# A change to a kernel

A Trainium2 kernel in raw Bass. Each change is traced through the code before it is run; then its result is given, and at the end why.

## The inputs

From the reference program:

~~~python
kernel_name = 'mk_adj_preln_d2_adj_64_445e79'
_drawn_inputs = setup_inputs
def setup_inputs(seed: int = 0):
    np.random.seed(seed)
    _w = jnp.asarray
    def _rec_inputs():
        import jax
        import jax.numpy as jnp
        _gk = jax.random.key(seed)
        x = -0.006082 + 1.001 * jax.random.normal(jax.random.fold_in(_gk, 1), (8192, 64), jnp.float32)
        _w = (1.0 + jnp.arange(8192, dtype=jnp.float32)) ** -0.5
        _w = _w / _w.mean()
        _pij = jnp.clip(0.000488281 * _w[:, None] * _w[None, :], 0.0, 1.0)
        _a = jax.random.uniform(jax.random.fold_in(_gk, 2), (8192, 8192)) < _pij
        adj = _a.astype(jnp.int32)
        return x, adj
    x, adj = _rec_inputs()
    def _L0_gnn_setup():
        import jax, jax.numpy as jnp
        import numpy as np
        ALPHA = 0.2
        NEG_INF = -9000000000000000.0
        key = jax.random.key(seed)
        k1, k2, k3, k4 = jax.random.split(key, 4)
        N, F_IN, F_OUT = (1024, 64, 64)
        h = jax.random.normal(k1, (N, F_IN), dtype=jnp.float32)
        adj = jax.random.randint(k2, (N, N), 0, 2, dtype=jnp.int32)
        lim_W = 1.414 * np.sqrt(6.0 / (F_IN + F_OUT))
        W = jax.random.uniform(k3, (F_IN, F_OUT), minval=-lim_W, maxval=lim_W, dtype=jnp.float32)
        lim_a = 1.414 * np.sqrt(6.0 / (2 * F_OUT + 1))
        a = jax.random.uniform(k4, (2 * F_OUT, 1), minval=-lim_a, maxval=lim_a, dtype=jnp.float32)
        return {'h': h, 'adj': adj, 'W': W, 'a': a}
    _L0_gnn_all = _L0_gnn_setup()
    _L0_gnn_in = {k: v for k, v in _L0_gnn_all.items() if k in ('W', 'a', )}
    del _L0_gnn_all
    def _L1_gnn_setup():
        import jax, jax.numpy as jnp
        import numpy as np
        N = 8192
        F_IN = 64
        F_OUT = 64
        NEG_SLOPE = 0.01
        MASK_FILL = -1000000000000.0
        key = jax.random.key(seed)
        k1, k2, k3, k4 = jax.random.split(key, 4)
        x = jax.random.normal(k1, (N, F_IN), dtype=jnp.float32)
        adj_matrix = jax.random.randint(k2, (N, N), 0, 2, dtype=jnp.int32)
        W = jax.random.normal(k3, (F_IN, F_OUT), dtype=jnp.float32) * (1.0 / np.sqrt(F_IN))
        a = jax.random.normal(k4, (2 * F_IN, 1), dtype=jnp.float32) * (1.0 / np.sqrt(2 * F_IN))
        return {'x': x, 'adj_matrix': adj_matrix, 'W': W, 'a': a}
    _L1_gnn_all = _L1_gnn_setup()
    _L1_gnn_in = {k: v for k, v in _L1_gnn_all.items() if k in ('W', 'a', )}
    del _L1_gnn_all
    return {
        "x": x,
        "adj": adj,
        "L0_gnn_W": _L0_gnn_in["W"],
        "L0_gnn_a": _L0_gnn_in["a"],
        "L1_gnn_W": _L1_gnn_in["W"],
        "L1_gnn_a": _L1_gnn_in["a"],
    }
def setup_inputs(seed=0):
    import zlib
    import numpy as np
    out = dict(_drawn_inputs(seed))
    spreads = {}
    factors = {}
    for name, (base, spread) in spreads.items():
        noise = np.random.default_rng([zlib.crc32(name.encode()), seed]).standard_normal(out[name].shape)
        drawn = base * np.exp(spread * noise) if base else spread * noise
        out[name] = jnp.asarray(drawn.astype(out[name].dtype))
    for name, factor in factors.items():
        out[name] = (out[name] * factor).astype(out[name].dtype)
    return out
~~~

## The kernel

This version passes the check below. Parts that the changes do not touch are left out, as marked.

~~~python
from contextlib import ExitStack
from math import exp
import numpy as np
import concourse.bass as bass
from concourse import mybir
P = 128
BITS = 16
WORDS = P // BITS
CHUNK_BLOCKS = 8
CHUNK = CHUNK_BLOCKS * P
ADJ_SLOTS = 8
EARLY_SLOTS = 4
MASK_SLOTS = 4
SIGN_SLOTS = 4
EARLY_SIGNS = 2
EPS = 1e-5
LO = 2.0 ** 11
TOP = 2.0 ** 14
SHIFT = 32.0
TINY = 2.0 ** -61
NEAR_ZERO = 2.0 ** -60
TWO_TWICE = 0x4040
ALU = mybir.AluOpType
ACT = mybir.ActivationFunctionType
AX = mybir.AxisListType
BF16 = mybir.dt.bfloat16
FP16 = mybir.dt.float16
FP8 = mybir.dt.float8e4
F32 = mybir.dt.float32
I32 = mybir.dt.int32
U16 = mybir.dt.uint16
U32 = mybir.dt.uint32
def two_layer_graph_attention(nc, x, adj, W0, a0, W1, a1, identity_in, powers_in, out):
    N, F = x.shape
    TILES = N // P
    BLOCKS = N // P
    CHUNKS = N // CHUNK
    HALF_CHUNKS = CHUNKS // 2
    HB = BLOCKS // 2
    TW = BLOCKS * WORDS
    HW = TW // 2
    C1 = F + 1
    PARTS = (3, 2)
    COLS = [p * C1 for p in PARTS]
    NORM_PARTS = ((0, BLOCKS // 4), (BLOCKS // 4, 3 * BLOCKS // 4), (3 * BLOCKS // 4, BLOCKS))
    LAST = len(NORM_PARTS) - 1
    GROUP = 4
    GROUPS = BLOCKS // GROUP
    LAYERS = ((W0, a0, 0.2), (W1, a1, 0.01))
    x1 = nc.dram_tensor("x_after_layer0", (N, F), F32).ap()
    threshold_dram = [nc.dram_tensor(f"threshold{l}", (BLOCKS, P), F32).ap() for l in range(2)]
    with ExitStack() as ctx:
        def sb(name, shape, dt):
            return ctx.enter_context(nc.sbuf_tensor(name, shape, dt))
        def ps(name, shape, dt=F32):
            return ctx.enter_context(nc.psum_tensor(name, shape, dt))
        def sem(name):
            return ctx.enter_context(nc.semaphore(name))
        packed = sb("packed_adj", [P, TILES * TW], U16)
        steep_values = sb("steep_values", [P, BLOCKS, 3, C1], BF16)
        shallow_values = sb("shallow_values", [P, BLOCKS, 2, C1], FP16)
        values = [steep_values, shallow_values]
        thresholds = sb("thresholds", [P, N], F32)
        work = sb("work", [P, 2, BLOCKS, P], FP8)
        adj_in = sb("adj_in", [P, ADJ_SLOTS, CHUNK], I32)
        mask = sb("mask", [P, MASK_SLOTS, CHUNK], FP8)
# ... lines 67 to 70 left out
        identity = sb("identity", [P, P], F32)
# ... lines 72 to 74 left out
        scale_a = sb("scale_a", [P, TILES], F32)
        scale_c = sb("scale_c", [P, TILES], F32)
        mean_wh = sb("mean_wh", [P, F], F32)
        scale_c_lo = sb("scale_c_lo", [P, TILES], F32)
        sums = sb("sums", [P, sum(PARTS), C1], F32)
        total = sb("total", [P, C1], F32)
        e_small = sb("e_small", [P, 4], F32)
        e_mid = sb("e_mid", [P, 4, F], F32)
# ... lines 83 to 85 left out
        ts = adj_in[:, 0:EARLY_SLOTS, :].rearrange("p a b -> p (a b)").bitcast(F32).rearrange("p (b f) -> p b f", b=BLOCKS)
        hs = adj_in[:, EARLY_SLOTS:, :].rearrange("p a b -> p (a b)").bitcast(F32).rearrange("p (b f) -> p b f", b=BLOCKS)
        hT = sign[:, 0:2, :].rearrange("p a b -> p (a b)").bitcast(F32).rearrange("p (s c) -> p s c", c=P)
        small = mask[:].rearrange("p a b -> p (a b)").bitcast(F32)
        cols = small[:, 0:8 * BLOCKS].rearrange("p (a b) -> p a b", a=8)
# ... lines 91 to 94 left out
        ones = spare[:, 0:P]
        wpair = spare[:, P:P + 2 * (F + 2)].rearrange("p (a b) -> p a b", a=2)
        w_twice = spare[:, P + 2 * (F + 2):P + 2 * (F + 2) + F]
        a_cols = sb("a_cols", [F, 2], F32)
        one_col = sb("one_col", [P, 8], F32)
        top = sb("top", [1, 1], F32)
        h_sums = sb("h_sums", [P, GROUPS], F32)
        h_mean = sb("h_mean", [P, 1], F32)
        mean_lhs = sb("mean_lhs", [P, P], F32)
        acc = [ps("acc_steep", [P, 512]), ps("acc_shallow", [P, 512])]
# ... lines 105 to 118 left out
        thr_rows_ready = sem("thr_rows_ready")
        scaled = sem("scaled")
        steep_cut = sem("steep_cut")
        shallow_cut = sem("shallow_cut")
        thr_stored = sem("thr_stored")
        thr_loaded = [sem(f"thr_loaded{h}") for h in range(2)]
        step = sem("dve_step")
# ... lines 126 to 138 left out
        dmax_ready = sem("dmax_ready")
        dmax_turned = sem("dmax_turned")
        top_ready = sem("top_ready")
        top_spread = sem("top_spread")
        exp_args = sem("exp_args")
        factors_ready = sem("factors_ready")
        thr_ready = sem("thr_ready")
        thr_turned = sem("thr_turned")
        dT_ready = sem("dT_ready")
        values_ready = sem("values_ready")
        mask_ready = sem("mask_ready")
# ... lines 150 to 163 left out
        EPI_STEPS = 5
# ... lines 165 to 211 left out
        def _(pool):
            for l in range(2):
                src = x if l == 0 else x1
                dst = x1 if l == 0 else out
                def rows(k, first=False):
                    if not first:
                        pool.wait_ge(out_ready, l * TILES + k)
                    pool.nop(nofuse=True)
                    pool.dma_start(x_in[:], src[bass.ds(k * P, P), :]).then_inc(x_in_loaded, 16)
                    n = l * TILES + k
                    pool.wait_ge(epi, EPI_STEPS * (n + 1))
                    pool.nop(nofuse=True)
                    nc.gpsimd.tensor_scalar(e_mid[:, 1, :], e_mid[:, 0, :], 0.0, None, ALU.min).then_inc(neg_ready, 1)
                    nc.gpsimd.tensor_scalar(e_mid[:, 3, :], e_mid[:, 0, :], 0.0, -1.0, ALU.max, ALU.add
                                            ).then_inc(elu_step, 1)
                    pool.wait_ge(elu_step, 2 * n + 1)
                    pool.wait_ge(x_in_loaded, 16 * (n + 1))
                    pool.nop(nofuse=True)
                    nc.gpsimd.tensor_tensor(e_mid[:, 3, :], e_mid[:, 3, :], x_in[:], ALU.add).then_inc(elu_step, 1)
                    pool.wait_ge(elu_step, 2 * n + 2)
                    pool.wait_ge(exp_ready, n + 1)
                    if not (l == 0 and isinstance(k, int) and k == 0):
                        pool.wait_ge(out_stored, 16 * n)
                    pool.nop(nofuse=True)
                    nc.gpsimd.tensor_tensor(x_out[:], e_mid[:, 3, :], e_mid[:, 2, :], ALU.add).then_inc(out_ready, 1)
                    pool.wait_ge(out_ready, n + 1)
                    pool.nop(nofuse=True)
                    pool.dma_start(dst[bass.ds(k * P, P), :], x_out[:]).then_inc(out_stored, 16)
                if l == 1:
                    pool.wait_ge(out_stored, 16 * TILES)
                rows(0, first=(l == 0))
                with pool.Fori(1, TILES) as k:
                    rows(k)
            pool.wait_ge(out_stored, 16 * 2 * TILES)
        @block.scalar
        def _(act):
            for l, (_, _, slope) in enumerate(LAYERS):
# ... lines 249 to 268 left out
                nc.scalar.activation(cols[:, 5, :], cols[:, 5, :], ACT.Exp).then_inc(factors_ready, 1)
                def signs(k, c):
                    n = l * TILES * CHUNKS + k * CHUNKS + c
                    if not (l == 0 and isinstance(k, int) and n < SIGN_SLOTS):
                        act.wait_ge(chunk_packed, n - (SIGN_SLOTS - 1))
                    act.nop(nofuse=True)
                    nc.scalar.activation(sign[:, c % SIGN_SLOTS, :], thresholds[:, c * CHUNK:(c + 1) * CHUNK],
                                         ACT.Sign, bias=s_row[:, bass.ds(k, 1)]).then_inc(sign_ready, 1)
                for n, (to, src, cut) in enumerate((
                        (steep_values[:, :, 0, 0:F], hs, steep_cut), (shallow_values[:, :, 0, 0:F], ts, shallow_cut),
                        (steep_values[:, :, 1, 0:F], hs, steep_cut))):
                    act.wait_ge(scaled, 4 * l + n + 1)
                    nc.scalar.activation(to, src, ACT.Copy).then_inc(cut, 1)
                    if n == 1:
                        act.wait_ge(thr_rows_ready, l + 1)
                        act.wait_ge(thr_loaded[0], 16 * (l + 1))
                        for c in range(EARLY_SIGNS):
                            signs(0, c)
                act.wait_ge(thr_loaded[1], 16 * (l + 1))
                def scaled_sums(k, w):
                    n = l * TILES + k
                    act.wait_ge(mat_used[w], n + 1)
                    if not (l == 0 and isinstance(k, int) and k == 0):
                        act.wait_ge(sums_used, n)
                    act.nop(nofuse=True)
                    if w == 0:
                        ins = nc.scalar.activation(sums[:, 0:3, :].rearrange("p t c -> p (t c)"), acc[0][:, 0:COLS[0]],
                                                   ACT.Copy, scale=scale_a[:, bass.ds(k, 1)])
                    else:
                        nc.scalar.activation(sums[:, 3, :], acc[1][:, 0:C1], ACT.Copy, scale=scale_c[:, bass.ds(k, 1)])
                        ins = nc.scalar.activation(sums[:, 4, :], acc[1][:, C1:2 * C1], ACT.Copy,
                                                   scale=scale_c_lo[:, bass.ds(k, 1)])
                    ins.then_inc(sums_ready[w], 1)
                def negative_exp(k):
                    act.wait_ge(neg_ready, l * TILES + k + 1)
                    nc.scalar.activation(e_mid[:, 2, :], e_mid[:, 1, :], ACT.Exp).then_inc(exp_ready, 1)
                def tile(k, first=False, next1=True, next2=True):
                    for c in range(HALF_CHUNKS, CHUNKS):
                        if next1:
                            signs(k + 1, c)
                        if c == HALF_CHUNKS and not first:
                            scaled_sums(k - 1, 1)
                        if c == CHUNKS - 2 and not first:
                            negative_exp(k - 1)
                    if next2:
                        signs(k + 2, 0)
                        signs(k + 2, 1)
                    scaled_sums(k, 0)
                    if next2:
                        for c in range(2, HALF_CHUNKS):
                            signs(k + 2, c)
                for c in range(EARLY_SIGNS, CHUNKS):
                    signs(0, c)
                for c in range(HALF_CHUNKS):
                    signs(1, c)
                tile(0, first=True)
                with act.Fori(1, TILES - 2) as k:
                    tile(k)
                tile(TILES - 2, next2=False)
                tile(TILES - 1, next1=False, next2=False)
                scaled_sums(TILES - 1, 1)
                negative_exp(TILES - 1)
        @block.tensor
        def _(pe):
            pe.wait_ge(consts_in, 32)
            for l in range(2):
                pe.wait_ge(params_in, 16 * 5 * (l + 1))
                pe.transpose(acc[0][0:F, 0:P], w_twice, identity[:]).then_inc(wt_done, 1)
                pe.wait_ge(wt_ready, l + 1)
                pe.matmul(acc[1][:, 0:2], wT, a_cols[:], start=True, stop=True).then_inc(wa_done, 1)
# ... lines 339 to 353 left out
                for g in range(GROUPS):
# ... lines 355 to 359 left out
                    for q in range(2):
                        w = 2 * (F + 2)
                        mm = pe.matmul(feat[g % 2][:, q * w:(q + 1) * w], hT[:, 2 * (g % 2) + q, :],
                                       wpair.rearrange("p a b -> p (a b)"), start=True, stop=True)
                    mm.then_inc(feat_done, 1)
                pe.wait_ge(dmax_ready, l + 1)
                pe.transpose(acc[0][0:1, 0:P], one_col[:, 0:1], identity[:]).then_inc(dmax_turned, 1)
                pe.wait_ge(top_ready, l + 1)
                pe.matmul(acc[0][:, 0:1], ones[0:1, :], top[:], start=True, stop=True
                          ).then_inc(top_spread, 1)
                pe.wait_ge(thr_ready, l + 1)
                pe.transpose(acc[0][0:BLOCKS, 0:P], cols[:, 7, :], identity[:]).then_inc(thr_turned, 1)
                pe.wait_ge(h_mean_ready, l + 1)
                pe.matmul(acc[1][:, 0:F], mean_lhs[:], w_twice, start=True, stop=True).then_inc(mean_done, 1)
                def pack_chunk(k, c):
                    n = l * TILES * CHUNKS + k * CHUNKS + c
# ... lines 376 to 382 left out
                    for b in range(CHUNK_BLOCKS):
                        at = (c % HALF_CHUNKS) * CHUNK_BLOCKS + b
                        for kind, tiles, slots in ((0, mask, MASK_SLOTS), (1, sign, SIGN_SLOTS)):
                            if kind == 0 and l == 1:
                                continue
                            mm = pe.matmul(pack[half][:, kind, at * WORDS:(at + 1) * WORDS],
                                           tiles[:, c % slots, b * P:(b + 1) * P], powers[:],
                                           start=True, stop=True)
                    mm.then_inc(chunk_packed, 1)
                def product(k, w, packing):
                    n = l * TILES + k
                    pe.wait_ge(mat_ready[w], n + 1)
                    if not (l == 0 and isinstance(k, int) and k == 0):
                        pe.wait_ge(sums_ready[w], n)
                    pe.nop(nofuse=True)
                    for b in range(BLOCKS):
                        mm = pe.matmul(acc[w][:, 0:COLS[w]], work[:, w, b, :],
                                       values[w][:, b, :, :].rearrange("p t c -> p (t c)"),
                                       start=(b == 0), stop=(b == BLOCKS - 1))
                        if b == BLOCKS - 1:
                            mm.then_inc(mat_used[w], 1)
                        share = BLOCKS // len(packing) if packing else 0
                        if packing and b % share == share - 1:
                            pack_chunk(*packing[b // share])
                def chunks(k, c0, c1):
                    return [(k, c) for c in range(c0, c1)]
                H = HALF_CHUNKS
                def tile(k, next1=True, next2=True):
                    product(k, 0, chunks(k + 1, H, CHUNKS) if next1 else [])
                    product(k, 1, chunks(k + 2, 0, H) if next2 else [])
                for c in range(CHUNKS):
                    pack_chunk(0, c)
                pe.wait_ge(values_ready, l + 1)
                pe.wait_ge(shallow_cut, 2 * (l + 1))
                product(0, 0, chunks(1, 0, CHUNKS))
                product(0, 1, chunks(2, 0, H))
                with pe.Fori(1, TILES - 2) as k:
                    tile(k)
                tile(TILES - 2, next2=False)
                tile(TILES - 1, next1=False, next2=False)
        @block.vector
        def _(dve):
            done = [0]
            def link(ins):
                done[0] += 1
                ins.then_inc(step, 1)
                dve.wait_ge(step, done[0])
            def per_row(col):
                return col.unsqueeze(2).to_broadcast([P, BLOCKS, F])
            for l, (_, _, slope) in enumerate(LAYERS):
# ... lines 433 to 483 left out
                                          ).then_inc(feat_read, 1)
                dve.wait_ge(feat_read, GROUPS * (l + 1))
                s, d = sd[:, :, 0], sd[:, :, 1]
                nc.vector.tensor_reduce(one_col[:, 0:1], d, AX.X, ALU.max).then_inc(dmax_ready, 1)
                dve.wait_ge(norm_ready, l + 1)
                link(nc.vector.tensor_scalar(one_col[:, 3:4], one_col[:, 4:5], 1.0, None, ALU.max))
                link(nc.vector.reciprocal(one_col[:, 6:7], one_col[:, 3:4]))
                link(nc.vector.tensor_scalar(one_col[:, 7:8], one_col[:, 6:7], TOP, None, ALU.mult))
                dve.wait_ge(dmax_turned, l + 1)
                nc.vector.tensor_reduce(top[:], acc[0][0:1, 0:P], AX.X, ALU.max).then_inc(top_ready, 1)
                dve.wait_ge(top_spread, l + 1)
                link(nc.vector.tensor_scalar(one_col[:, 1:2], acc[0][:, 0:1], -1.0, SHIFT, ALU.mult, ALU.add))
                link(nc.vector.tensor_scalar(one_col[:, 2:3], acc[0][:, 0:1], -slope, None, ALU.mult))
                link(nc.vector.tensor_scalar(cols[:, 6, :], s, one_col[:, 1:2], 1.0 - slope, ALU.subtract, ALU.mult))
                nc.vector.tensor_scalar(cols[:, 4, :], cols[:, 6, :], 0.0, None, ALU.min)
                nc.vector.tensor_scalar(cols[:, 5, :], cols[:, 6, :], -1.0, 0.0, ALU.mult, ALU.min
                                        ).then_inc(exp_args, 1)
                for v, to in ((d, cols[:, 7, :]), (s, s_row[:])):
# ... lines 502 to 504 left out
                    if v is d:
# ... lines 506 to 509 left out
                        dve.wait_ge(thr_turned, l + 1)
                        nc.vector.tensor_copy(dT, acc[0][0:BLOCKS, 0:P]).then_inc(dT_ready, 1)
                    else:
                        nc.vector.tensor_scalar(to.bitcast(U32), cols[:, 1, :].bitcast(U32), 1, 1,
                                                ALU.logical_shift_right, ALU.logical_shift_left
                                                ).then_inc(thr_rows_ready, 1)
                dve.wait_ge(factors_ready, l + 1)
                steep_f, shallow_f, rest = cols[:, 2, :], cols[:, 3, :], cols[:, 6, :]
                nc.vector.tensor_tensor(hs, xs, per_row(steep_f), ALU.mult).then_inc(scaled, 1)
                link(nc.vector.tensor_scalar(shallow_f, shallow_f, one_col[:, 7:8], None, ALU.mult))
                nc.vector.tensor_tensor(ts, xs, per_row(shallow_f), ALU.mult).then_inc(scaled, 1)
                link(nc.vector.tensor_reduce(h_mean[:], h_sums[:], AX.X, ALU.add))
                nc.vector.tensor_scalar(mean_lhs[:], ones, h_mean[:], 1.0 / N, ALU.mult, ALU.mult
                                        ).then_inc(h_mean_ready, 1)
                link(nc.vector.tensor_scalar(scale_c[:], cols[:, 5, :], one_col[:, 3:4], exp(slope * SHIFT) / TOP,
                                             ALU.mult, ALU.mult))
                nc.vector.tensor_scalar(scale_c_lo[:], scale_c[:], 1.0 / LO, None, ALU.mult)
                v = shallow_values[:, :, :, F]
                link(nc.vector.tensor_copy(v[:, :, 0], shallow_f))
                link(nc.vector.tensor_tensor(rest, shallow_f, v[:, :, 0], ALU.subtract))
                nc.vector.tensor_scalar(v[:, :, 1], rest, LO, None, ALU.mult)
                dve.wait_ge(mean_done, l + 1)
                nc.vector.tensor_copy(mean_wh[:], acc[1][:, 0:F])
                dve.wait_ge(steep_cut, 2 * l + 1)
                nc.vector.tensor_tensor(hs, hs, steep_values[:, :, 0, 0:F], ALU.subtract).then_inc(scaled, 1)
                dve.wait_ge(shallow_cut, 2 * l + 1)
                nc.vector.tensor_tensor(ts, ts, shallow_values[:, :, 0, 0:F], ALU.subtract).then_inc(scaled, 1)
                v, rest = steep_values[:, :, :, F], cols[:, 7, :]
                link(nc.vector.tensor_copy(v[:, :, 0], steep_f))
                link(nc.vector.tensor_tensor(rest, steep_f, v[:, :, 0], ALU.subtract))
                link(nc.vector.tensor_copy(v[:, :, 1], rest))
                link(nc.vector.tensor_tensor(v[:, :, 2], rest, v[:, :, 1], ALU.subtract))
                dve.wait_ge(scaled, 4 * l + 4)
                nc.vector.tensor_scalar(shallow_values[:, :, 1, 0:F], ts, LO, None, ALU.mult).then_inc(shallow_cut, 1)
                dve.wait_ge(steep_cut, 2 * l + 2)
                nc.vector.tensor_tensor(steep_values[:, :, 2, 0:F], hs, steep_values[:, :, 1, 0:F], ALU.subtract
                                        ).then_inc(values_ready, 1)
                def masks(k, *chunks):
                    if l == 1:
                        return
                    for c in chunks:
                        n = k * CHUNKS + c
                        loads = CHUNKS // ADJ_SLOTS * k + c // ADJ_SLOTS + 1
                        dve.wait_ge(adj_loaded[c % ADJ_SLOTS], 16 * loads)
                        if not (isinstance(k, int) and n < MASK_SLOTS):
                            dve.wait_ge(chunk_packed, n - (MASK_SLOTS - 1))
                        dve.nop(nofuse=True)
                        nc.vector.tensor_scalar(mask[:, c % MASK_SLOTS, :], adj_in[:, c % ADJ_SLOTS, :], 0.0, None,
                                                ALU.is_gt, saturate=False).then_inc(mask_ready, 1)
                def read_words(k, half):
                    n = l * TILES + k
                    dve.wait_ge(chunk_packed, n * CHUNKS + (half + 1) * HALF_CHUNKS)
                    if l == 0:
                        nc.vector.tensor_copy(packed[:, bass.ds(k * TW + half * HW, HW)], pack[half][:, 0, :])
                    if not (l == 0 and isinstance(k, int) and k == 0):
                        dve.wait_ge(mat_ready[1], n)
                    nc.vector.tensor_scalar(sign_words[:, half * HW:(half + 1) * HW], pack[half][:, 1, :],
                                            float(2 ** BITS - 1), 0.5, ALU.add, ALU.mult).then_inc(words_read, 1)
# ... lines 568 to 578 left out
                def unpack(k, w):
                    n = l * TILES + k
                    if not (l == 0 and isinstance(k, int) and k == 0):
                        dve.wait_ge(mat_used[w], n)
                    dve.wait_ge(split_step, 2 * n + 1 + w)
                    words = (steep_words, shallow_words)[w][:].rearrange("p (b g) -> p b g", b=BLOCKS)
                    to = work[:, w].bitcast(U16)
                    for b in range(BITS // 2):
                        if b <= 6:
                            shift, op = 6 - b, ALU.logical_shift_left
                        else:
                            shift, op = b - 6, ALU.logical_shift_right
                        ins = nc.vector.tensor_scalar(to[:, :, b * WORDS:(b + 1) * WORDS], words, shift,
                                                      TWO_TWICE, op, ALU.bitwise_and)
                    ins.then_inc(mat_ready[w], 1)
                def epilogue(k):
                    n = l * TILES + k
                    at = [0]
                    def then(ins):
                        at[0] += 1
                        ins.then_inc(epi, 1)
                        dve.wait_ge(epi, n * EPI_STEPS + at[0])
                    if not (l == 0 and isinstance(k, int) and k == 0):
                        dve.wait_ge(epi, n * EPI_STEPS)
                        dve.wait_ge(out_ready, n)
                    dve.wait_ge(sums_ready[0], n + 1)
                    dve.wait_ge(sums_ready[1], n + 1)
                    ins = nc.vector.tensor_reduce(total[:], sums[:].rearrange("p t c -> p c t"),
                                                  AX.X, ALU.add)
                    ins.then_inc(sums_used, 1)
                    dve.wait_ge(sums_used, n + 1)
                    den, empty, full, inv = total[:, F:F + 1], e_small[:, 0:1], e_small[:, 1:2], e_small[:, 2:3]
                    then(nc.vector.tensor_scalar(empty, den, 0.0, None, ALU.is_equal))
                    then(nc.vector.tensor_tensor(full, den, empty, ALU.add))
                    then(nc.vector.reciprocal(inv, full))
                    then(nc.vector.tensor_scalar(e_mid[:, 0, :], total[:, 0:F], inv, None, ALU.mult))
                    then(nc.vector.scalar_tensor_tensor(e_mid[:, 0, :], mean_wh[:], empty, e_mid[:, 0, :],
                                                        ALU.mult, ALU.add))
                def tile(k, first=False, next1=True, next2=True):
                    H = HALF_CHUNKS
                    if next1:
                        masks(k + 1, H, H + 1)
                    unpack(k, 1)
                    if next1:
                        read_words(k + 1, 0)
                        masks(k + 1, H + 2)
                    if not first:
                        epilogue(k - 1)
                    if next1:
                        masks(k + 1, H + 3)
                    if next2:
                        masks(k + 2, 0, 1, 2)
                    if next1:
                        read_words(k + 1, 1)
                        split_words(k + 1)
                        unpack(k + 1, 0)
                    if next2:
                        masks(k + 2, 3)
                dve.wait_ge(thr_stored, 16 * (l + 1))
                masks(0, *range(HALF_CHUNKS))
                masks(0, *range(HALF_CHUNKS, CHUNKS))
                read_words(0, 0)
                masks(1, 0, 1, 2)
                read_words(0, 1)
                split_words(0)
                unpack(0, 0)
                masks(1, 3)
                tile(0, first=True)
                with dve.Fori(1, TILES - 2) as k:
                    tile(k)
                tile(TILES - 2, next2=False)
                tile(TILES - 1, next1=False, next2=False)
                epilogue(TILES - 1)
                dve.wait_ge(out_ready, TILES * (l + 1))
_INS = ["x", "adj", "L0_gnn_W", "L0_gnn_a", "L1_gnn_W", "L1_gnn_a"]
def kernel(**inputs):
# ... lines 655 to 664 left out
    for name, a in given.items():
        arrays[f"in_{name}"] = a
        args.append(nc.dram_tensor(f"in_{name}", a.shape, _mybir.dt.from_np(a.dtype), kind="ExternalInput").ap())
    n, f = given["x"].shape
    args.append(nc.dram_tensor("out_x", (n, f), _mybir.dt.float32, kind="ExternalOutput").ap())
# ... lines 670 to 673 left out
~~~

## The check

Each version is built for the chip and then run in the instruction-level simulator with its race detector on. The run must end, and the outputs must be finite and agree with the reference within bounds. A version can fail by a data race, a semaphore race, a deadlock, NaN or inf, wrong values, a read of memory that it has not written, or a refusal by the build. The simulator fills memory that was never written with NaN and refuses most reads of bytes that still belong to an earlier tile. The race detector takes semaphore waits and drains, with what follows from them, as order. Queue order serves between TensorE's matmuls and transposes, except in the row-tile case below; on another engine it does not order a compute instruction's write after an earlier compute instruction's read, whatever the distance. It also counts as data races, when nothing orders them, two engines on one PSUM bank and 32-partition quadrant, reads included; two matmuls from different row tiles of one tiling mode into one bank and quadrant; and two Pool instructions in which different Q7 cores both read or both write the same 16 partitions, the cores being counted from each operand's start partition. A wait on an engine's compute instruction covers its earlier compute instructions. Most reads of SBUF or PSUM bytes last written under another tensor's name are refused, padding included.

## Change 1, to the kernel above

~~~diff
--- before.py
+++ after.py
@@ -17,6 +17,7 @@
 LO = 2.0 ** 11
 TOP = 2.0 ** 14
 SHIFT = 32.0
+NARROW = 12.0
 TINY = 2.0 ** -61
 NEAR_ZERO = 2.0 ** -60
 TWO_TWICE = 0x4040
@@ -40,8 +41,7 @@
     TW = BLOCKS * WORDS
     HW = TW // 2
     C1 = F + 1
-    PARTS = (3, 2)
-    COLS = [p * C1 for p in PARTS]
+    WIDE_PARTS, PARTS = 3, 2
     NORM_PARTS = ((0, BLOCKS // 4), (BLOCKS // 4, 3 * BLOCKS // 4), (3 * BLOCKS // 4, BLOCKS))
     LAST = len(NORM_PARTS) - 1
     GROUP = 4
@@ -57,9 +57,10 @@
         def sem(name):
             return ctx.enter_context(nc.semaphore(name))
         packed = sb("packed_adj", [P, TILES * TW], U16)
-        steep_values = sb("steep_values", [P, BLOCKS, 3, C1], BF16)
-        shallow_values = sb("shallow_values", [P, BLOCKS, 2, C1], FP16)
-        values = [steep_values, shallow_values]
+        steep_wide = sb("steep_values", [P, BLOCKS, WIDE_PARTS, C1], BF16)[:]
+        steep_narrow = steep_wide.rearrange("p b t c -> p (b t c)").bitcast(FP16)[:, 0:BLOCKS * PARTS * C1].rearrange(
+            "p (b t c) -> p b t c", b=BLOCKS, t=PARTS)
+        shallow_values = sb("shallow_values", [P, BLOCKS, PARTS, C1], FP16)[:]
         thresholds = sb("thresholds", [P, N], F32)
         work = sb("work", [P, 2, BLOCKS, P], FP8)
         adj_in = sb("adj_in", [P, ADJ_SLOTS, CHUNK], I32)
@@ -76,7 +77,8 @@
         scale_c = sb("scale_c", [P, TILES], F32)
         mean_wh = sb("mean_wh", [P, F], F32)
         scale_c_lo = sb("scale_c_lo", [P, TILES], F32)
-        sums = sb("sums", [P, sum(PARTS), C1], F32)
+        sums = sb("sums", [P, PARTS + WIDE_PARTS, C1], F32)
+        scale_a_lo = sb("scale_a_lo", [P, TILES], F32)
         total = sb("total", [P, C1], F32)
         e_small = sb("e_small", [P, 4], F32)
         e_mid = sb("e_mid", [P, 4, F], F32)
@@ -96,8 +98,9 @@
         wpair = spare[:, P:P + 2 * (F + 2)].rearrange("p (a b) -> p a b", a=2)
         w_twice = spare[:, P + 2 * (F + 2):P + 2 * (F + 2) + F]
         a_cols = sb("a_cols", [F, 2], F32)
-        one_col = sb("one_col", [P, 8], F32)
-        top = sb("top", [1, 1], F32)
+        one_col = sb("one_col", [P, 13], F32)
+        top = sb("top", [2, 1], F32)
+        flag = sb("narrow_flag", [1, 2], I32)
         h_sums = sb("h_sums", [P, GROUPS], F32)
         h_mean = sb("h_mean", [P, 1], F32)
         mean_lhs = sb("mean_lhs", [P, P], F32)
@@ -140,6 +143,7 @@
         dmax_turned = sem("dmax_turned")
         top_ready = sem("top_ready")
         top_spread = sem("top_spread")
+        flag_ready = sem("flag_ready")
         exp_args = sem("exp_args")
         factors_ready = sem("factors_ready")
         thr_ready = sem("thr_ready")
@@ -274,59 +278,74 @@
                     act.nop(nofuse=True)
                     nc.scalar.activation(sign[:, c % SIGN_SLOTS, :], thresholds[:, c * CHUNK:(c + 1) * CHUNK],
                                          ACT.Sign, bias=s_row[:, bass.ds(k, 1)]).then_inc(sign_ready, 1)
-                for n, (to, src, cut) in enumerate((
-                        (steep_values[:, :, 0, 0:F], hs, steep_cut), (shallow_values[:, :, 0, 0:F], ts, shallow_cut),
-                        (steep_values[:, :, 1, 0:F], hs, steep_cut))):
-                    act.wait_ge(scaled, 4 * l + n + 1)
-                    nc.scalar.activation(to, src, ACT.Copy).then_inc(cut, 1)
-                    if n == 1:
-                        act.wait_ge(thr_rows_ready, l + 1)
-                        act.wait_ge(thr_loaded[0], 16 * (l + 1))
-                        for c in range(EARLY_SIGNS):
-                            signs(0, c)
-                act.wait_ge(thr_loaded[1], 16 * (l + 1))
-                def scaled_sums(k, w):
+                def cut_values(narrow):
+                    steep = steep_narrow if narrow else steep_wide
+                    for n, (to, src, by, cut) in enumerate((
+                            (steep[:, :, 0, 0:F], hs, 1.0, steep_cut), (shallow_values[:, :, 0, 0:F], ts, 1.0, shallow_cut),
+                            (steep[:, :, 1, 0:F], hs, LO if narrow else 1.0, steep_cut))):
+                        act.wait_ge(scaled, 4 * l + n + 1)
+                        nc.scalar.activation(to, src, ACT.Copy, scale=by).then_inc(cut, 1)
+                        if n == 1:
+                            act.wait_ge(thr_rows_ready, l + 1)
+                            act.wait_ge(thr_loaded[0], 16 * (l + 1))
+                            for c in range(EARLY_SIGNS):
+                                signs(0, c)
+                    act.wait_ge(thr_loaded[1], 16 * (l + 1))
+                act.wait_ge(flag_ready, l + 1)
+                is_narrow = act.value_load(flag[0:1, l:l + 1])
+                with act.If(is_narrow == 1):
+                    cut_values(True)
+                with act.Else():
+                    cut_values(False)
+                def scaled_sums(k, w, narrow):
                     n = l * TILES + k
                     act.wait_ge(mat_used[w], n + 1)
                     if not (l == 0 and isinstance(k, int) and k == 0):
                         act.wait_ge(sums_used, n)
                     act.nop(nofuse=True)
-                    if w == 0:
-                        ins = nc.scalar.activation(sums[:, 0:3, :].rearrange("p t c -> p (t c)"), acc[0][:, 0:COLS[0]],
-                                                   ACT.Copy, scale=scale_a[:, bass.ds(k, 1)])
+                    if w == 0 and not narrow:
+                        ins = nc.scalar.activation(sums[:, PARTS:, :].rearrange("p t c -> p (t c)"),
+                                                   acc[0][:, 0:WIDE_PARTS * C1], ACT.Copy,
+                                                   scale=scale_a[:, bass.ds(k, 1)])
                     else:
-                        nc.scalar.activation(sums[:, 3, :], acc[1][:, 0:C1], ACT.Copy, scale=scale_c[:, bass.ds(k, 1)])
-                        ins = nc.scalar.activation(sums[:, 4, :], acc[1][:, C1:2 * C1], ACT.Copy,
-                                                   scale=scale_c_lo[:, bass.ds(k, 1)])
+                        at, high, low = ((PARTS, scale_a, scale_a_lo), (0, scale_c, scale_c_lo))[w]
+                        nc.scalar.activation(sums[:, at, :], acc[w][:, 0:C1], ACT.Copy, scale=high[:, bass.ds(k, 1)])
+                        ins = nc.scalar.activation(sums[:, at + 1, :], acc[w][:, C1:2 * C1], ACT.Copy,
+                                                   scale=low[:, bass.ds(k, 1)])
                     ins.then_inc(sums_ready[w], 1)
                 def negative_exp(k):
                     act.wait_ge(neg_ready, l * TILES + k + 1)
                     nc.scalar.activation(e_mid[:, 2, :], e_mid[:, 1, :], ACT.Exp).then_inc(exp_ready, 1)
-                def tile(k, first=False, next1=True, next2=True):
+                def tile(k, narrow, first=False, next1=True, next2=True):
                     for c in range(HALF_CHUNKS, CHUNKS):
                         if next1:
                             signs(k + 1, c)
                         if c == HALF_CHUNKS and not first:
-                            scaled_sums(k - 1, 1)
+                            scaled_sums(k - 1, 1, narrow)
                         if c == CHUNKS - 2 and not first:
                             negative_exp(k - 1)
                     if next2:
                         signs(k + 2, 0)
                         signs(k + 2, 1)
-                    scaled_sums(k, 0)
+                    scaled_sums(k, 0, narrow)
                     if next2:
                         for c in range(2, HALF_CHUNKS):
                             signs(k + 2, c)
+                def tiles(narrow):
+                    tile(0, narrow, first=True)
+                    with act.Fori(1, TILES - 2) as k:
+                        tile(k, narrow)
+                    tile(TILES - 2, narrow, next2=False)
+                    tile(TILES - 1, narrow, next1=False, next2=False)
+                    scaled_sums(TILES - 1, 1, narrow)
                 for c in range(EARLY_SIGNS, CHUNKS):
                     signs(0, c)
                 for c in range(HALF_CHUNKS):
                     signs(1, c)
-                tile(0, first=True)
-                with act.Fori(1, TILES - 2) as k:
-                    tile(k)
-                tile(TILES - 2, next2=False)
-                tile(TILES - 1, next1=False, next2=False)
-                scaled_sums(TILES - 1, 1)
+                with act.If(is_narrow == 1):
+                    tiles(True)
+                with act.Else():
+                    tiles(False)
                 negative_exp(TILES - 1)
         @block.tensor
         def _(pe):
@@ -363,10 +382,10 @@
                                        wpair.rearrange("p a b -> p (a b)"), start=True, stop=True)
                     mm.then_inc(feat_done, 1)
                 pe.wait_ge(dmax_ready, l + 1)
-                pe.transpose(acc[0][0:1, 0:P], one_col[:, 0:1], identity[:]).then_inc(dmax_turned, 1)
+                pe.transpose(acc[0][0:2, 0:P], one_col[:, 8:10], identity[:]).then_inc(dmax_turned, 1)
                 pe.wait_ge(top_ready, l + 1)
-                pe.matmul(acc[0][:, 0:1], ones[0:1, :], top[:], start=True, stop=True
-                          ).then_inc(top_spread, 1)
+                pe.matmul(acc[0][:, 0:1], ones[0:1, :], top[0:1, :], start=True, stop=True)
+                pe.matmul(acc[0][:, 1:2], ones[0:2, :], top[:], start=True, stop=True).then_inc(top_spread, 1)
                 pe.wait_ge(thr_ready, l + 1)
                 pe.transpose(acc[0][0:BLOCKS, 0:P], cols[:, 7, :], identity[:]).then_inc(thr_turned, 1)
                 pe.wait_ge(h_mean_ready, l + 1)
@@ -389,15 +408,16 @@
                                            tiles[:, c % slots, b * P:(b + 1) * P], powers[:],
                                            start=True, stop=True)
                     mm.then_inc(chunk_packed, 1)
-                def product(k, w, packing):
+                def product(k, w, narrow, packing):
                     n = l * TILES + k
                     pe.wait_ge(mat_ready[w], n + 1)
                     if not (l == 0 and isinstance(k, int) and k == 0):
                         pe.wait_ge(sums_ready[w], n)
                     pe.nop(nofuse=True)
+                    values = shallow_values if w == 1 else steep_narrow if narrow else steep_wide
                     for b in range(BLOCKS):
-                        mm = pe.matmul(acc[w][:, 0:COLS[w]], work[:, w, b, :],
-                                       values[w][:, b, :, :].rearrange("p t c -> p (t c)"),
+                        mm = pe.matmul(acc[w][:, 0:values.shape[2] * C1], work[:, w, b, :],
+                                       values[:, b, :, :].rearrange("p t c -> p (t c)"),
                                        start=(b == 0), stop=(b == BLOCKS - 1))
                         if b == BLOCKS - 1:
                             mm.then_inc(mat_used[w], 1)
@@ -407,25 +427,32 @@
                 def chunks(k, c0, c1):
                     return [(k, c) for c in range(c0, c1)]
                 H = HALF_CHUNKS
-                def tile(k, next1=True, next2=True):
-                    product(k, 0, chunks(k + 1, H, CHUNKS) if next1 else [])
-                    product(k, 1, chunks(k + 2, 0, H) if next2 else [])
+                def tile(k, narrow, next1=True, next2=True):
+                    product(k, 0, narrow, chunks(k + 1, H, CHUNKS) if next1 else [])
+                    product(k, 1, narrow, chunks(k + 2, 0, H) if next2 else [])
+                def tiles(narrow):
+                    product(0, 0, narrow, chunks(1, 0, CHUNKS))
+                    product(0, 1, narrow, chunks(2, 0, H))
+                    with pe.Fori(1, TILES - 2) as k:
+                        tile(k, narrow)
+                    tile(TILES - 2, narrow, next2=False)
+                    tile(TILES - 1, narrow, next1=False, next2=False)
                 for c in range(CHUNKS):
                     pack_chunk(0, c)
                 pe.wait_ge(values_ready, l + 1)
                 pe.wait_ge(shallow_cut, 2 * (l + 1))
-                product(0, 0, chunks(1, 0, CHUNKS))
-                product(0, 1, chunks(2, 0, H))
-                with pe.Fori(1, TILES - 2) as k:
-                    tile(k)
-                tile(TILES - 2, next2=False)
-                tile(TILES - 1, next1=False, next2=False)
+                pe.wait_ge(flag_ready, l + 1)
+                is_narrow = pe.value_load(flag[0:1, l:l + 1])
+                with pe.If(is_narrow == 1):
+                    tiles(True)
+                with pe.Else():
+                    tiles(False)
         @block.vector
         def _(dve):
             done = [0]
-            def link(ins):
-                done[0] += 1
-                ins.then_inc(step, 1)
+            def link(ins, by=1):
+                done[0] += by
+                ins.then_inc(step, by)
                 dve.wait_ge(step, done[0])
             def per_row(col):
                 return col.unsqueeze(2).to_broadcast([P, BLOCKS, F])
@@ -484,16 +511,21 @@
                                           ).then_inc(feat_read, 1)
                 dve.wait_ge(feat_read, GROUPS * (l + 1))
                 s, d = sd[:, :, 0], sd[:, :, 1]
-                nc.vector.tensor_reduce(one_col[:, 0:1], d, AX.X, ALU.max).then_inc(dmax_ready, 1)
+                link(nc.vector.tensor_reduce(one_col[:, 12:13], d, AX.X, ALU.min))
+                nc.vector.tensor_reduce(one_col[:, 8:9], d, AX.X, ALU.max)
+                nc.vector.tensor_scalar(one_col[:, 9:10], one_col[:, 12:13], -1.0, None, ALU.mult
+                                        ).then_inc(dmax_ready, 1)
                 dve.wait_ge(norm_ready, l + 1)
                 link(nc.vector.tensor_scalar(one_col[:, 3:4], one_col[:, 4:5], 1.0, None, ALU.max))
                 link(nc.vector.reciprocal(one_col[:, 6:7], one_col[:, 3:4]))
                 link(nc.vector.tensor_scalar(one_col[:, 7:8], one_col[:, 6:7], TOP, None, ALU.mult))
                 dve.wait_ge(dmax_turned, l + 1)
-                nc.vector.tensor_reduce(top[:], acc[0][0:1, 0:P], AX.X, ALU.max).then_inc(top_ready, 1)
+                nc.vector.tensor_reduce(top[:], acc[0][0:2, 0:P], AX.X, ALU.max).then_inc(top_ready, 1)
                 dve.wait_ge(top_spread, l + 1)
                 link(nc.vector.tensor_scalar(one_col[:, 1:2], acc[0][:, 0:1], -1.0, SHIFT, ALU.mult, ALU.add))
                 link(nc.vector.tensor_scalar(one_col[:, 2:3], acc[0][:, 0:1], -slope, None, ALU.mult))
+                link(nc.vector.tensor_scalar(one_col[:, 0:1], acc[0][:, 1:2], NARROW, None, ALU.is_le))
+                nc.vector.tensor_copy(flag[0:1, l:l + 1], one_col[0:1, 0:1]).then_inc(flag_ready, 1)
                 link(nc.vector.tensor_scalar(cols[:, 6, :], s, one_col[:, 1:2], 1.0 - slope, ALU.subtract, ALU.mult))
                 nc.vector.tensor_scalar(cols[:, 4, :], cols[:, 6, :], 0.0, None, ALU.min)
                 nc.vector.tensor_scalar(cols[:, 5, :], cols[:, 6, :], -1.0, 0.0, ALU.mult, ALU.min
@@ -513,14 +545,22 @@
                         nc.vector.tensor_scalar(to.bitcast(U32), cols[:, 1, :].bitcast(U32), 1, 1,
                                                 ALU.logical_shift_right, ALU.logical_shift_left
                                                 ).then_inc(thr_rows_ready, 1)
+                link(nc.vector.tensor_scalar(one_col[:, 5:6], one_col[:, 0:1], -1.0, 1.0, ALU.mult, ALU.add))
+                for to, of, by in ((10, 7, exp(-SHIFT)), (11, 3, exp(SHIFT) / TOP)):
+                    link(nc.vector.tensor_scalar(one_col[:, to:to + 1], one_col[:, of:of + 1], one_col[:, 0:1], by,
+                                                 ALU.mult, ALU.mult))
+                link(nc.vector.tensor_scalar(one_col[:, 10:12], one_col[:, 10:12], one_col[:, 5:6], None, ALU.add))
                 dve.wait_ge(factors_ready, l + 1)
                 steep_f, shallow_f, rest = cols[:, 2, :], cols[:, 3, :], cols[:, 6, :]
+                link(nc.vector.tensor_scalar(steep_f, steep_f, one_col[:, 10:11], None, ALU.mult))
                 nc.vector.tensor_tensor(hs, xs, per_row(steep_f), ALU.mult).then_inc(scaled, 1)
                 link(nc.vector.tensor_scalar(shallow_f, shallow_f, one_col[:, 7:8], None, ALU.mult))
                 nc.vector.tensor_tensor(ts, xs, per_row(shallow_f), ALU.mult).then_inc(scaled, 1)
                 link(nc.vector.tensor_reduce(h_mean[:], h_sums[:], AX.X, ALU.add))
                 nc.vector.tensor_scalar(mean_lhs[:], ones, h_mean[:], 1.0 / N, ALU.mult, ALU.mult
                                         ).then_inc(h_mean_ready, 1)
+                link(nc.vector.tensor_scalar(scale_a[:], scale_a[:], one_col[:, 11:12], None, ALU.mult))
+                nc.vector.tensor_scalar(scale_a_lo[:], scale_a[:], 1.0 / LO, None, ALU.mult)
                 link(nc.vector.tensor_scalar(scale_c[:], cols[:, 5, :], one_col[:, 3:4], exp(slope * SHIFT) / TOP,
                                              ALU.mult, ALU.mult))
                 nc.vector.tensor_scalar(scale_c_lo[:], scale_c[:], 1.0 / LO, None, ALU.mult)
@@ -530,20 +570,36 @@
                 nc.vector.tensor_scalar(v[:, :, 1], rest, LO, None, ALU.mult)
                 dve.wait_ge(mean_done, l + 1)
                 nc.vector.tensor_copy(mean_wh[:], acc[1][:, 0:F])
-                dve.wait_ge(steep_cut, 2 * l + 1)
-                nc.vector.tensor_tensor(hs, hs, steep_values[:, :, 0, 0:F], ALU.subtract).then_inc(scaled, 1)
-                dve.wait_ge(shallow_cut, 2 * l + 1)
-                nc.vector.tensor_tensor(ts, ts, shallow_values[:, :, 0, 0:F], ALU.subtract).then_inc(scaled, 1)
-                v, rest = steep_values[:, :, :, F], cols[:, 7, :]
-                link(nc.vector.tensor_copy(v[:, :, 0], steep_f))
-                link(nc.vector.tensor_tensor(rest, steep_f, v[:, :, 0], ALU.subtract))
-                link(nc.vector.tensor_copy(v[:, :, 1], rest))
-                link(nc.vector.tensor_tensor(v[:, :, 2], rest, v[:, :, 1], ALU.subtract))
-                dve.wait_ge(scaled, 4 * l + 4)
-                nc.vector.tensor_scalar(shallow_values[:, :, 1, 0:F], ts, LO, None, ALU.mult).then_inc(shallow_cut, 1)
-                dve.wait_ge(steep_cut, 2 * l + 2)
-                nc.vector.tensor_tensor(steep_values[:, :, 2, 0:F], hs, steep_values[:, :, 1, 0:F], ALU.subtract
-                                        ).then_inc(values_ready, 1)
+                def cut_values(narrow):
+                    steep = steep_narrow if narrow else steep_wide
+                    dve.wait_ge(steep_cut, 2 * l + 1)
+                    nc.vector.tensor_tensor(hs, hs, steep[:, :, 0, 0:F], ALU.subtract).then_inc(scaled, 1)
+                    dve.wait_ge(shallow_cut, 2 * l + 1)
+                    nc.vector.tensor_tensor(ts, ts, shallow_values[:, :, 0, 0:F], ALU.subtract).then_inc(scaled, 1)
+                    v, rest = steep[:, :, :, F], cols[:, 7, :]
+                    by = 2 if narrow else 1
+                    link(nc.vector.tensor_copy(v[:, :, 0], steep_f), by)
+                    link(nc.vector.tensor_tensor(rest, steep_f, v[:, :, 0], ALU.subtract), by)
+                    if not narrow:
+                        link(nc.vector.tensor_copy(v[:, :, 1], rest))
+                        link(nc.vector.tensor_tensor(v[:, :, 2], rest, v[:, :, 1], ALU.subtract))
+                    dve.wait_ge(scaled, 4 * l + 4)
+                    nc.vector.tensor_scalar(shallow_values[:, :, 1, 0:F], ts, LO, None, ALU.mult
+                                            ).then_inc(shallow_cut, 1)
+                    dve.wait_ge(steep_cut, 2 * l + 2)
+                    if narrow:
+                        last = nc.vector.tensor_scalar(v[:, :, 1], rest, LO, None, ALU.mult)
+                    else:
+                        last = nc.vector.tensor_tensor(steep[:, :, 2, 0:F], hs, steep[:, :, 1, 0:F], ALU.subtract)
+                    last.then_inc(values_ready, 1)
+                dve.wait_ge(flag_ready, l + 1)
+                is_narrow = dve.value_load(flag[0:1, l:l + 1])
+                before = done[0]
+                with dve.If(is_narrow == 1):
+                    cut_values(True)
+                done[0] = before
+                with dve.Else():
+                    cut_values(False)
                 def masks(k, *chunks):
                     if l == 1:
                         return
@@ -591,7 +647,7 @@
                         ins = nc.vector.tensor_scalar(to[:, :, b * WORDS:(b + 1) * WORDS], words, shift,
                                                       TWO_TWICE, op, ALU.bitwise_and)
                     ins.then_inc(mat_ready[w], 1)
-                def epilogue(k):
+                def epilogue(k, narrow):
                     n = l * TILES + k
                     at = [0]
                     def then(ins):
@@ -603,7 +659,8 @@
                         dve.wait_ge(out_ready, n)
                     dve.wait_ge(sums_ready[0], n + 1)
                     dve.wait_ge(sums_ready[1], n + 1)
-                    ins = nc.vector.tensor_reduce(total[:], sums[:].rearrange("p t c -> p c t"),
+                    parts = PARTS + (PARTS if narrow else WIDE_PARTS)
+                    ins = nc.vector.tensor_reduce(total[:], sums[:, 0:parts, :].rearrange("p t c -> p c t"),
                                                   AX.X, ALU.add)
                     ins.then_inc(sums_used, 1)
                     dve.wait_ge(sums_used, n + 1)
@@ -614,7 +671,7 @@
                     then(nc.vector.tensor_scalar(e_mid[:, 0, :], total[:, 0:F], inv, None, ALU.mult))
                     then(nc.vector.scalar_tensor_tensor(e_mid[:, 0, :], mean_wh[:], empty, e_mid[:, 0, :],
                                                         ALU.mult, ALU.add))
-                def tile(k, first=False, next1=True, next2=True):
+                def tile(k, narrow, first=False, next1=True, next2=True):
                     H = HALF_CHUNKS
                     if next1:
                         masks(k + 1, H, H + 1)
@@ -623,7 +680,7 @@
                         read_words(k + 1, 0)
                         masks(k + 1, H + 2)
                     if not first:
-                        epilogue(k - 1)
+                        epilogue(k - 1, narrow)
                     if next1:
                         masks(k + 1, H + 3)
                     if next2:
@@ -635,6 +692,7 @@
                     if next2:
                         masks(k + 2, 3)
                 dve.wait_ge(thr_stored, 16 * (l + 1))
+                dve.wait_ge(values_ready, l + 1)
                 masks(0, *range(HALF_CHUNKS))
                 masks(0, *range(HALF_CHUNKS, CHUNKS))
                 read_words(0, 0)
@@ -643,12 +701,17 @@
                 split_words(0)
                 unpack(0, 0)
                 masks(1, 3)
-                tile(0, first=True)
-                with dve.Fori(1, TILES - 2) as k:
-                    tile(k)
-                tile(TILES - 2, next2=False)
-                tile(TILES - 1, next1=False, next2=False)
-                epilogue(TILES - 1)
+                def tiles(narrow):
+                    tile(0, narrow, first=True)
+                    with dve.Fori(1, TILES - 2) as k:
+                        tile(k, narrow)
+                    tile(TILES - 2, narrow, next2=False)
+                    tile(TILES - 1, narrow, next1=False, next2=False)
+                    epilogue(TILES - 1, narrow)
+                with dve.If(is_narrow == 1):
+                    tiles(True)
+                with dve.Else():
+                    tiles(False)
                 dve.wait_ge(out_ready, TILES * (l + 1))
 _INS = ["x", "adj", "L0_gnn_W", "L0_gnn_a", "L1_gnn_W", "L1_gnn_a"]
 def kernel(**inputs):
~~~

### Trace

1. The hunks, in order.
- `NARROW = 12.0`; `WIDE_PARTS, PARTS = 3, 2`; `COLS` goes.
- `steep_narrow` is an FP16 view over the `steep_values` tensor.
- `sums` stays [P, 5, 65] with shallow parts at 0:2 and steep parts at 2:5. New `scale_a_lo`, `flag` [1, 2] I32, semaphore `flag_ready`. `one_col` grows to 13 columns, `top` to [2, 1].
- ScalarE: `value_load` of `flag`, If/Else around `cut_values` and `tiles`.
- TensorE: transpose of `one_col[:, 8:10]`, a second matmul into `acc[0][:, 1:2]`, If/Else around `tiles`.
- VectorE: `link(ins, by)`; min of `d`; the flag; `one_col` columns 5, 10, 11; scaling of `steep_f` and `scale_a`; If/Else twice; a new `wait_ge(values_ready, l + 1)`.

2. Shapes and operands. `steep_values` holds 64·3·65 = 12480 two-byte elements; the view takes 64·2·65 = 8320, inside it and under the same tensor name. The transpose writes fp32 to partitions 0:2 of `acc[0]`. `ones[0:2, :]` against `top[:]` contracts over 2 rows: max(d) + max(−d), the range of d, lands in column 1 on all 128 partitions. Its `start=True` clears written-bits only, so column 0 keeps its data. The product writes 130 or 195 columns, under 512. SBUF grows by about 300 bytes a partition; the total cannot be formed, since lines 67 to 85 are partly left out.

3. Semaphore counts in both branches. `step`: the narrow branch makes 2 links of 2, the wide branch 4 links of 1, so both add 4, and `done[0] = before` gives the Else branch the same base. Narrow waits are `before+2` and `before+4`, each met by one increment exactly. Per layer each branch adds 2 to `scaled` on VectorE (4 with the two before it), 2 to `steep_cut`, 1 + 1 to `shallow_cut`, 1 to `values_ready`. Layer 1 waits `scaled` 5, 6, 7 on ScalarE and 8 on VectorE, as `4 * l + n + 1` and `4 * l + 4` give. Does `then_inc(step, 2)` build? The Trainium skill (Trainium Kernel Development and Optimization) says compute semaphores increment by 1; it names no refusal for 2. This stays open as a build risk.

4. The flag. `tensor_copy(flag[0:1, l:l + 1], one_col[0:1, 0:1])` follows the linked `is_le`, and increments `flag_ready`. All three engines run `wait_ge(flag_ready, l + 1)` before `value_load`. Layer 1 writes column 1, other bytes than layer 0 loaded. Can ScalarE's wait deadlock? The flag needs only `top_spread`, which needs `top_ready`, `dmax_turned`, `dmax_ready`; none depends on ScalarE code after the wait.

5. `one_col[:, 12:13]`, `8:9`, `9:10`. The min is linked before column 9 reads it. Column 8 carries no increment, but `dmax_ready` on the next instruction covers it for TensorE's wait. In layer 1 the writes to 8:10 follow TensorE's layer-0 read through `dve.wait_ge(dmax_turned, 1)`, and the write to column 12 follows its layer-0 read through later links.

6. PSUM `acc[0]`. VectorE's reduce reads `acc[0][0:2, 0:P]` after `dmax_turned`; both matmuls wait `top_ready`. The three VectorE reads of columns 0 and 1 wait `top_spread`, set on the second matmul. Both matmuls start at partition 0, the same row tile. The next transpose waits `thr_ready`; its increment is not printed, but the reads are each linked before the loop over `(d, ...)`, so any VectorE increment there covers them.

7. `one_col[:, 5:6]`. Is column 5 in use? The printed passing code uses 0, 1, 2, 3, 4, 6, 7. The norm code is left out. The write sits after `dve.wait_ge(norm_ready, l + 1)`, so a ScalarE compute use up to that increment would be ordered before it.

8. `steep_f` in place. `link(tensor_scalar(steep_f, steep_f, one_col[:, 10:11], ...))` follows `wait_ge(factors_ready, l + 1)`, which covers ScalarE's earlier writes to `cols[:, 2, :]`; the link orders it before the `hs` product.

9. `scale_a` in place. Who writes it first? No printed line; `cols[:, 4, :]` is the matching exp argument and the ScalarE lines before `factors_ready` are left out. A ScalarE write there is covered by `factors_ready`. Is the new VectorE write ordered before ScalarE's read? `scaled_sums(0, 0)` waits `mat_used[0]`, whose matmuls wait `mat_ready[0]` from VectorE's later `unpack`, so `scale_a` and `scale_a_lo` are covered. In layer 1 the write to `scale_a_lo` follows `epilogue(63)`, which waited `sums_ready[0] >= 64`.

10. Narrow cut. ScalarE's third copy reads `hs` after `scaled >= 4l + 3`, VectorE's subtraction. VectorE writes column F = 64 of each part, ScalarE columns 0:64: disjoint two-byte elements. `last` reads `rest`, linked, after `steep_cut >= 2l + 2`, so `values_ready` carries ScalarE's part 1 to TensorE. `rest` is `cols[:, 7, :]`, which lies in `mask`; the next `masks(0, ...)` overwrites it. That write after read on one engine is closed by the new `dve.wait_ge(values_ready, l + 1)`.

11. `sums`, tiles 0, 31, 63. Narrow writes parts 2, 3 (w = 0) and 0, 1 (w = 1); the reduce reads `0:4`, never the unwritten part 4. Wide writes 2:5 and reads 0:5. The `sums_used` and `sums_ready` waits are unchanged: n = 0 skips, n = 31 waits 31, n = 127 waits 127. A layer that switches form rewrites every element it reads, after `mat_used` of the earlier layer has passed through the epilogue.

12. Values. With M = max(norm, 1): column 10 = narrow·(TOP/M)·e^−32 + (1 − narrow), column 11 = narrow·M·e^32/TOP + (1 − narrow); their product is 1 in both cases. `SHIFT − max d` in column 1 indicates `steep_f` = e^(d − max + 32); that activation is left out. Scaled, it lies in [2^14·e^−12/M, 2^14/M], about 0.1/M at the low end, a normal fp16 number. The high end times a feature is bounded as the shallow values already are with `one_col[:, 7:8]`, 16384 against 65504. The low part times 2^11 is no larger than the value. `scale_a` ≤ 1 times 4.8e9·M, times sums up to about 1e9, stays far below 3e38. Hi plus lo keeps about 22 bits.

13. Control flow. `If`, `Else` and `Fori` are now nested per engine, with one loaded value held across each layer. Every engine reads the same flag, so they take the same branch. On register limits for this nesting the Trainium skill does not say.

14. Weighing. No printed line gives a certain fault. Open are the build's treatment of an increment of 2, of the nested branches and of the small SBUF growth, and the unseen writer of `scale_a`. The riskiest new access is the read of `cols[:, 7, :]` by `last` before `masks` overwrites it, closed by `dve.wait_ge(values_ready, l + 1)`. The forecast is a pass, with a build refusal the likeliest alternative.

Verdict before the run: it passes the check (chance of passing: 62 in 100).

### Result

The version passed the check.

## Why change 1 passed

A near version failed with a data race:

~~~text
RaceCondition: Single-core race (core 0)
WRITE(mask) without proper synchronization with prior op READ(mask) which is DVE instruction #110, but this WRITE is only synchronized with DVE instructions through #109.
Prior Instruction I-5658 : DVE TensorScalarPtr wait:S[steep_cut]>=2 out=[dt.float16@steep_values_set+129:[[12480, 128], [130, 64]]] in=[dt.float32@mask_set+448:[[1024, 128], [1, 64]], 2048] op0=AluOpType.mult reverse0=False op1=AluOpType.bypass reverse1=False apply_transpose=False is_tensor_scalar_addr=False is_scalar_tensor_tensor=False is_tensor_tensor_scan=False negate_second_output=False  update:S[values_ready]++1
[cut]
~~~

From that version to this one:

~~~diff
--- before.py
+++ after.py
@@ -693,4 +693,5 @@
                         masks(k + 2, 3)
                 dve.wait_ge(thr_stored, 16 * (l + 1))
+                dve.wait_ge(values_ready, l + 1)
                 masks(0, *range(HALF_CHUNKS))
                 masks(0, *range(HALF_CHUNKS, CHUNKS))
~~~

The weak point is `rest = cols[:, 7, :]`. `cols` is a view of `small`, and `small` is `mask` read as F32. In the narrow branch the last VectorE instruction, `tensor_scalar(v[:, :, 1], rest, LO, None, ALU.mult)`, reads `rest` and has no `link` after it. In layer 0 the next printed write to those bytes is in `masks(0, ...)`, on the same engine; in layer 1 `masks` returns without writing.

The check's rule decides the case: outside TensorE, queue order does not order a compute instruction's write after an earlier compute instruction's read. `dve.wait_ge(values_ready, l + 1)` waits for that instruction's own increment.

The near version lacks this line, and its message fits. I-5658 waits `steep_cut>=2` and increments `values_ready`. It reads fp32 at `mask_set+448` = 7·64, which is `cols[:, 7, :]`, with 2048 = `LO`. It writes fp16 at 129 = 65 + 64 with step 130, which is `v[:, :, 1]` of `steep_narrow`. The write is cut from the message. Slot 1 covers bytes 1024 to 2047 and `rest` bytes 1792 to 2047, so it is likely the `masks` write of chunk 1.

In the original kernel every read of this `rest` was linked, and the final instruction read only `hs` and `steep_values`. The Trainium skill (VectorE: DVE Perf Modes) measures a same-engine hazard for read after write; harm on a chip from this write after read is not run.

The trace in hindsight. Step 10 decided it: it placed `rest` in `mask`, saw the later `masks(0, ...)` write and closed it with the new wait; step 14 ranked it riskiest. Step 4 says too much with "needs only": VectorE also passes `dve.wait_ge(norm_ready, l + 1)` before it raises `top_ready` and writes the flag, and the increment of `norm_ready` is left out; the pass shows that no deadlock follows.

The pass settles the build doubts of steps 3, 13 and 2: the increment of 2, the nested branches and the SBUF growth all built. The near version's message shows the narrow branch taken in layer 0; which branch layer 1 took is not shown. Steps 6, 7, 9 and 12 rested on left-out lines: the `thr_ready` increment, column 5 in the norm code, the first writer of `scale_a`, and the activation that forms `steep_f`.

To carry over. When a change makes an unlinked instruction read scratch that is a view over another buffer, find the next write to those bytes, on the same engine too, and the semaphore wait that covers the read. Do this for each branch of a new If/Else, since the branches may end on different operands.
